# A change to a kernel

A Trainium2 kernel in raw Bass. Each change is traced through the code before it is run; then its result is given, and at the end why.

## The inputs

From the reference program:

~~~python
kernel_name = 'mk_prb_d4_jaxref_r8_578ae8'
~~~

The reference program's inputs, by name, type and shape:

~~~text
L0_attn_x: float32 [8, 512, 128]
L0_attn_Wq: float32 [128, 128]
L0_attn_bq: float32 [128]
L0_attn_Wk: float32 [128, 128]
L0_attn_bk: float32 [128]
L0_attn_Wv: float32 [128, 128]
L0_attn_bv: float32 [128]
L0_attn_temperature: float32 [16, 1, 1]
L0_ffn_w_gate: int32 [384, 128]
L0_ffn_w_up: int32 [384, 128]
L0_ffn_w_down: int32 [128, 384]
L1_attn_Wq: float32 [128, 128]
L1_attn_bq: float32 [128]
L1_attn_Wk: float32 [128, 128]
L1_attn_bk: float32 [128]
L1_attn_Wv: float32 [128, 128]
L1_attn_bv: float32 [128]
L1_attn_Wo: float32 [128, 128]
L1_attn_bo: float32 [128]
L1_ffn_r1_w: float32 [64, 134]
L1_ffn_r1_b: float32 [64]
L1_ffn_r2_w: float32 [32, 64]
L1_ffn_w_up: float32 [32, 512, 128]
L1_ffn_w_down: float32 [32, 128, 256]
L1_ffn_a_up: float32 [16, 256, 128]
L1_ffn_a_down: float32 [16, 128, 128]
L2_attn_Wq: float32 [128, 128]
L2_attn_Wk: float32 [128, 128]
L2_attn_Wv: float32 [128, 128]
L2_attn_Wm1: float32 [32, 128]
L2_attn_bm1: float32 [32]
L2_attn_Wm2: float32 [16, 32]
L2_attn_bm2: float32 [16]
L2_attn_Wproj: float32 [128, 128]
L2_attn_Wfc: float32 [512, 128]
L2_attn_Wcp: float32 [128, 512]
L2_ffn_w_g: float32 [8, 128]
L2_ffn_c_fc: float32 [8, 128, 512]
L2_ffn_c_proj: float32 [8, 512, 128]
L3_attn_Wq: float32 [128, 128]
L3_attn_Wk: float32 [128, 128]
L3_attn_Wv: float32 [128, 128]
L3_attn_Wb: float32 [128, 4]
L3_attn_conv_q_w: float32 [128, 4]
L3_attn_conv_k_w: float32 [128, 4]
L3_attn_conv_v_w: float32 [128, 4]
L3_attn_ms_w3: float32 [128, 3]
L3_attn_ms_w15: float32 [128, 15]
L3_attn_ms_w31: float32 [128, 31]
L3_attn_kernel_mix_w: float32 [96, 32]
L3_attn_channel_mixer_w: float32 [128, 128]
L3_attn_fusion_w1: float32 [140, 256]
L3_attn_fusion_b1: float32 [256]
L3_attn_fusion_w2: float32 [256, 12]
L3_attn_fusion_b2: float32 [12]
L3_attn_o_norm_w: float32 [32]
L3_attn_Wo: float32 [128, 128]
L3_ffn_v_first: float32 [4, 256, 128]
L3_ffn_capital_shares: float32 [3]
L3_ffn_ln1_w: float32 [128]
L3_ffn_ln1_b: float32 [128]
L3_ffn_ln2_w: float32 [128]
L3_ffn_ln2_b: float32 [128]
L3_ffn_Wr: float32 [128, 128]
L3_ffn_Wv: float32 [128, 128]
L3_ffn_Wo: float32 [128, 128]
L3_ffn_Ws: float32 [128, 128]
L3_ffn_K_rwkv: float32 [2, 128, 512]
L3_ffn_V_rwkv: float32 [2, 512, 128]
L3_ffn_conf_rwkv: float32 [2, 128]
L3_ffn_W1: float32 [128, 128]
L3_ffn_W2: float32 [128, 128]
L3_ffn_W3: float32 [128, 128]
L3_ffn_conf_trans: float32 [128]
L3_ffn_w_diff: float32 [128]
L3_ffn_W_aff: float32 [128, 3]
L3_ffn_W_bridge: float32 [128, 128]
~~~

## The kernel

This version passes the check below. Parts that the changes do not touch are left out, as marked.

~~~python
import itertools
from contextlib import ExitStack
import numpy as np
import concourse.bass as bass
from concourse import mybir
F32 = mybir.dt.float32
I32 = mybir.dt.int32
U32 = mybir.dt.uint32
BF16 = mybir.dt.bfloat16
F16 = mybir.dt.float16
ALU = mybir.AluOpType
ACT = mybir.ActivationFunctionType
AX = mybir.AxisListType
NB, T, C = 8, 512, 128
R = T // 128
# ... lines 16 to 22 left out
    def sb(self, name, shape, dt=F32):
        return self.ctx.enter_context(self.nc.sbuf_tensor(name, shape, dt))
# ... lines 25 to 38 left out
def layer_norm(nc, g, tag, src, dst, dst_T, scale=1.0, bias=None, by_row=False, ahead=None, again=False):
    ctx = ExitStack()
    with ctx:
# ... lines 42 to 51 left out
        with nc.Block(no_gpsimd_drain=True) as block:
# ... lines 53 to 81 left out
            def _(a):
                a.wait_ge(var_ready, 1)
                a.activation(std[:], var[:], ACT.Sqrt).then_inc(std_ready, 1)
                for b in range(NB):
# ... lines 86 to 91 left out
                    a.activation(out, turned_rows, ACT.Identity, scale=scale,
                                 bias=0.0 if bias is None else bias).then_inc(copied, 1)
# ... lines 94 to 117 left out
def load_heads(sp, rows, dst, b, half, order, sem):
# ... lines 119 to 129 left out
def load_rows(eng, rows, dst, sem):
# ... lines 131 to 133 left out
def attention0(nc, g, w, ahead):
    ctx = ExitStack()
    with ctx:
# ... lines 137 to 146 left out
        FIRST = 2
# ... lines 148 to 151 left out
        with c1:
# ... lines 153 to 161 left out
            with nc.Block(no_gpsimd_drain=True) as block:
# ... lines 163 to 171 left out
                def _(pe):
                    pe.wait_ge(g.a0_loaded, 7 * 16)
                    for b in range(FIRST):
# ... lines 175 to 179 left out
                        pe.matmul(ps[s][:, 2], Wq[:], g.XT[:, b], start=True, stop=True).then_inc(S["projected"], 1)
# ... lines 181 to 209 left out
                def _(a):
# ... lines 211 to 215 left out
                    for b in range(FIRST):
                        s = b % 2
                        a.wait_ge(S["projected"], b + 1)
                        a.activation(QT[:, b], ps[s][:, 2].rearrange("c (r p) -> c r p", r=R), ACT.Identity,
                                     bias=bq[:]).then_inc(S["q_read"], 1)
# ... lines 221 to 240 left out
        S = {n: g.sem(f"a0_{n}") for n in (
            "scores_ready", "max_ready", "exp_ready", "scale_ready", "used", "added",
            "k_made", "k_read", "v_made", "kv_ready", "q_made", "q_read", "parts_ready", "spilled")}
# ... lines 244 to 257 left out
        with nc.Block(no_gpsimd_drain=True) as block:
# ... lines 259 to 287 left out
            def _(v):
# ... lines 289 to 308 left out
                def take_k(n):
                    ps_p = next_bank(n - 1)
# ... lines 311 to 317 left out
                def take_v(n):
                    ps_p = next_bank(n - 1)
# ... lines 320 to 341 left out
            def _(a):
                def body(b, s, has_prev):
                    for u in range(NU):
                        rd, i, r, r1, q = unit(u)
                        if u == 25 and b + FIRST < NB:
                            a.wait_ge(S["q_made"], b + 1)
                            a.activation(QT[:, b + FIRST], next_bank(b)[:].rearrange("c (r p) -> c r p", r=R), ACT.Identity,
                                         bias=bq[:]).then_inc(S["q_read"], 1)
# ... lines 350 to 352 left out
                        for x in range(2):
                            m = a.activation(E[:, u % NE, x], bank(b, u)[:, x], ACT.Exp,
                                             bias=nmax[:, rd % 2, r1, x, q:q + 1], accum_out=Z[:, rd % 2, r1, x, q:q + 1])
# ... lines 356 to 358 left out
            def _(pe):
# ... lines 360 to 385 left out
                def next_rows(b, u):
                    ps_p, x = next_bank(b), g.XT[:, b + FIRST]
# ... lines 388 to 427 left out
def ffn0(nc, g, w, ahead):
    NH = 3
    ctx = ExitStack()
    with ctx:
# ... lines 432 to 439 left out
        S = {n: g.sem(f"f0_{n}") for n in ("weights", "gu", "sig", "h", "out", "added")}
        with nc.Block(no_gpsimd_drain=True) as block:
# ... lines 442 to 471 left out
            def _(a):
                for b in range(NB):
                    for n in range(NH):
# ... lines 475 to 478 left out
                        a.activation(sig[:, n], ps_g[:, n], ACT.Sigmoid).then_inc(S["sig"], 1)
# ... lines 480 to 505 left out
def projection1(nc, g, k, weights, weights_loaded, rows):
    W, bqk, bv, trig = weights
# ... lines 508 to 514 left out
    ps_p = [k.ps(f"a1_proj{i}", [128, T]) for i in range(4)]
    ps_v = k.ps("a1_proj_v", [128, T])
    S = {n: g.sem(f"a1p_{n}") for n in ("projected", "evicted", "v_done", "v_read", "mixed", "rotated", "rested", "cast")}
# ... lines 518 to 522 left out
    def product(pe, n):
        b, j = divmod(n, 5)
        x = g.XT[:, b]
        if j < 4:
# ... lines 527 to 529 left out
            pe.matmul(ps_p[i % 4][:], W[:, 2 * h + c], x, start=True, stop=True).then_inc(S["projected"], 1)
# ... lines 531 to 592 left out
         "rows": [[nc.alloc_semaphore(f"a1_rows{s}{hf}") for hf in range(2)] for s in range(2)]}
# ... lines 594 to 620 left out
def attend1(nc, g, A, P, batches, move, ahead, Y, got, weight):
    SCALE = float(1.0 / np.sqrt(HD))
    KR = HD * TERMS
    max_rows, V1, nmax, maxT, max_rest, max_parts, OZ, rZ, rZw, S = (P[n] for n in (
        "max_rows", "V1", "nmax", "maxT", "max_rest", "max_parts", "OZ", "rZ", "rZw", "sems"))
# ... lines 626 to 631 left out
    with ctx:
# ... lines 633 to 669 left out
        with nc.Block(no_gpsimd_drain=True) as block:
# ... lines 671 to 869 left out
            def _(pe):
# ... lines 871 to 894 left out
                NP, W = 2, 256
# ... lines 896 to 972 left out
                if ends:
# ... lines 974 to 977 left out
                    project(NB - 1, slice(0, 4), slot_bank(n)[:, 0]).then_inc(S["slot_made"], 1)
def top_two(v, P, hits, tops, rev, eq, rest, q):
# ... lines 980 to 982 left out
    src = P
    for n in range(2):
# ... lines 985 to 994 left out
        if n == 0:
            v.scalar_tensor_tensor(rest, hits[0], -1e30, P, ALU.mult, ALU.add)
            v.drain()
            src = rest
# ... lines 999 to 1016 left out
def turn_rows(nc, g, tag, src, dst, E, beside=None):
# ... lines 1018 to 1049 left out
def route1(nc, g, w, tops, idx_put, idx_get, ahead, A, weights, weights_loaded, rows):
    NE, CAP = 32, int(1.25 * NTOK / 32)
# ... lines 1052 to 1054 left out
    with ctx:
        k = Core(nc, ctx)
        NT = NB * R
        P = k.sb("f1_P", [128, NT, NE])
# ... lines 1059 to 1066 left out
        with c1:
# ... lines 1068 to 1082 left out
            with nc.Block(no_gpsimd_drain=True) as block:
# ... lines 1084 to 1101 left out
                    v.scalar_tensor_tensor(col(4), q[:], float(C), moment(2), ALU.mult, ALU.add).then_inc(S["sums"], 1)
# ... lines 1103 to 1118 left out
                def _(a):
# ... lines 1120 to 1124 left out
                    def hidden(b):
# ... lines 1126 to 1128 left out
                        a.activation(hT[:, b % 2], ps_h[b % 2][:], ACT.Gelu, bias=b1[:]).then_inc(S["h_ready"], 1)
                    for i in range(NG):
                        if i == 2:
                            a.wait_ge(S["sums"], 1)
                            for n in (1, 4):
                                c = stats[:, :, n:n + 1].rearrange("p t o -> p (t o)")
                                a.activation(c, c, ACT.Sqrt).then_inc(S["roots"], 1)
# ... lines 1136 to 1240 left out
        with c3:
# ... lines 1242 to 1269 left out
            small = ps_d[:, 0, 0].bitcast(I32)
# ... lines 1271 to 1451 left out
        rows = g.slots1.rearrange("(e p two) c -> e p two c", p=NTOK // 64 * 5 // 4, two=2)
# ... lines 1453 to 1457 left out
def experts1(nc, g, E, ye, stored):
    NE, CAP = 32, int(1.25 * NTOK / 32)
# ... lines 1460 to 1462 left out
    with ctx:
# ... lines 1464 to 1467 left out
        sg = k.sb("f1_sg", [128, 2, 3, CAP])
# ... lines 1469 to 1473 left out
        S = {n: g.sem(f"f1e_{n}") for n in ("x_turned", "xT_ready", "gu_done", "sg_ready", "h_ready", "y_done", "y_ready")}
        with nc.Block(no_gpsimd_drain=True) as block:
# ... lines 1476 to 1488 left out
            def _(pe):
# ... lines 1490 to 1509 left out
                def down_products(e):
# ... lines 1511 to 1513 left out
                    if e >= 2:
                        pe.wait_ge(S["y_ready"], e - 1)
                    for h in range(2):
                        for n, W in enumerate((down[:, s, 0], down[:, s, 1], adown[:, i, 0])):
                            m = pe.matmul(ps_y[0:HALF, e % 2, h * C:(h + 1) * C], hd[:, e % 2, n, h * HALF:(h + 1) * HALF],
                                          W, start=(n == 0), stop=(n == 2))
# ... lines 1520 to 1552 left out
            def _(a):
                def out(e):
# ... lines 1555 to 1557 left out
                    a.copy(ye[:, e % NL].rearrange("p h c -> p (h c)"), ps_y[0:HALF, e % 2, 0:2 * C]).then_inc(S["y_ready"], 1)
# ... lines 1559 to 1568 left out
            def _(pool):
                out_rows = g.outs1.rearrange("(e p two) c -> e p two c", p=HALF, two=2)
                for e in range(NE):
                    pool.wait_ge(S["y_ready"], e + 1)
                    pool.dma_start(out_rows[e], ye[:, e % NL]).then_inc(stored[e % NL], 16)
def layer1(nc, g, w):
    ctx = ExitStack()
    with ctx:
# ... lines 1577 to 1584 left out
        def load_weights(sp):
            for t, src in zip(weights, (w["L1_W"], w["L1_bqk"], w["L1_attn_bv"].unsqueeze(0).broadcast_to([128, C]),
                                        w["rope"])):
                sp.dma_start(t[:], src).then_inc(weights_loaded, 16)
# ... lines 1589 to 1591 left out
        P = attention_state1(nc, k)
# ... lines 1593 to 1626 left out
        def fetch(pool, m):
# ... lines 1628 to 1630 left out
            for i, (t, n) in enumerate(pairs[PER_HALF * (m - NB):PER_HALF * (m - NB) + PER_HALF]):
                pace(pool, m, i)
                pool.indirect_dma_start(
                    Y[:, n, t, :], None, g.outs1,
                    bass.IndirectOffsetOnAxis(ap=idx_get[n][:, t:t + 1], axis=0)).then_inc(got[t // R], 16)
# ... lines 1636 to 1638 left out
def route2(nc, g, w, tops, idx_put, mix, consts, loaded, scatter_first):
    NE, CAP = 8, int(1.25 * NTOK * 2 / 8)
    NT = NB * R
    KE = 2 * NE
    QUADS = NB // 4
    ctx = ExitStack()
    with ctx:
# ... lines 1646 to 1661 left out
        ps_p = k.ps("f2_ps_p", [128, NB, R, KE])
        S = {n: g.sem(f"f2_{n}") for n in ("scores_done", "scores_read", "scores_turned", "logits_ready",
                                           "hits_ready", "counted", "put_ready", "gap_ready", "exp_ready", "nbm2_ready",
                                           "hid_done", "hid_ready", "made", "taken")}
        with nc.Block(no_gpsimd_drain=True) as block:
# ... lines 1667 to 1671 left out
            def _(pe):
# ... lines 1673 to 1697 left out
                def hidden(b):
                    if b >= 2:
                        pe.wait_ge(S["hid_ready"], b - 1)
                    pe.matmul(ps_h[b % 2][:], mix["Wm1"][:], g.XT[:, b], start=True, stop=True).then_inc(S["hid_done"], 1)
# ... lines 1702 to 1780 left out
            def _(a):
                def hidden(b):
                    a.wait_ge(S["hid_done"], b + 1)
                    a.activation(hid[:, b % 2], ps_h[b % 2][:], ACT.Relu, bias=mix["bm1"][:]).then_inc(S["hid_ready"], 1)
# ... lines 1785 to 1788 left out
                for b in range(NB):
# ... lines 1790 to 1796 left out
                    for n, name in enumerate(("v", "q", "k", "gk", "keep")):
                        a.wait_ge(S["made"], 4 * b + min(n, 3) + 1)
                        out, src = mix[name][:, b], ps_x[min(n, 3)][:]
# ... lines 1800 to 1806 left out
def experts_and_scan2(nc, g, w, mix, yT, first, bufs, weights_at, put, ahead, stored):
    NE, CAP = 8, int(1.25 * NTOK * 2 / 8)
# ... lines 1809 to 1820 left out
    with ctx:
# ... lines 1822 to 1833 left out
        S = {n: g.sem(f"f2m_{n}") for n in ("x_turned", "xT_ready", "h_done", "r_ready", "h_ready", "y_done", "y_ready",
# ... lines 1835 to 1838 left out
        with nc.Block(no_gpsimd_drain=True) as block:
# ... lines 1840 to 1863 left out
            def _(pool):
                for t in range(TILES):
                    pool.wait_ge(S["y_ready"], t + 1)
# ... lines 1867 to 1873 left out
            def _(pe):
# ... lines 1875 to 1924 left out
                def down_products(t):
                    pe.wait_ge(S["h_ready"], t + 1)
                    if t:
                        pe.wait_ge(S["y_ready"], t)
# ... lines 1929 to 1953 left out
            def _(a):
# ... lines 1955 to 1972 left out
                def out(t):
# ... lines 1974 to 1976 left out
                    a.copy(ye[:, t % 2].rearrange("p h c -> p (h c)"), ps_y[:, 0:2 * C]).then_inc(S["y_ready"], 1)
# ... lines 1978 to 2051 left out
        S = {n: g.sem(f"{tag}_{n}") for n in ("k_spread", "v_spread", "expanded", "k_read", "kv_done", "scanned", "state_ready", "picked",
                                           "y_read")}
# ... lines 2054 to 2153 left out
def finish2(nc, g, weights, weights_loaded, yT, Y, got, stored, weight):
# ... lines 2155 to 2157 left out
    with ctx:
# ... lines 2159 to 2161 left out
        sq = k.sb("a2_sq", [128, 2, R, C])
# ... lines 2163 to 2165 left out
        ps_p = k.ps("a2_ps_p", [128, T])
        ps_f = [k.ps(f"a2_ps_f{i}", [128, T]) for i in range(3)]
        ps_m = [k.ps(f"a2_ps_m{i}", [128, T]) for i in range(2)]
        S = {n: g.sem(f"a2m_{n}") for n in ("y_done", "p_done", "p_read", "sq_ready", "y_added", "f_done",
                                            "f_read", "h_ready", "m_steps", "m_done", "m_added")}
        with nc.Block(no_gpsimd_drain=True) as block:
# ... lines 2172 to 2181 left out
            def _(pe):
                def project(b):
                    if b >= 2:
                        pe.wait_ge(S["y_added"], b - 1)
                        pe.wait_ge(S["sq_ready"], b - 1)
# ... lines 2187 to 2192 left out
                    pe.matmul(ps_p[:], Wp[:], yT[:, b], start=True, stop=True).then_inc(S["p_done"], 1)
# ... lines 2194 to 2223 left out
            def _(a):
                def taken(b):
# ... lines 2226 to 2228 left out
                    a.copy(ypT[:, b % 2], ps_p[:]).then_inc(S["p_read"], 1)
# ... lines 2230 to 2232 left out
                    a.activation(sq[:, b % 2].rearrange("p r c -> p (r c)"), ps_y[b % 2][:], ACT.Square
                                 ).then_inc(S["sq_ready"], 1)
# ... lines 2235 to 2248 left out
            def _(v):
# ... lines 2250 to 2258 left out
                def add_y(b):
                    v.wait_ge(S["sq_ready"], b + 1)
                    v.tensor_tensor(g.X[:, b], g.X[:, b], ps_y[b % 2][:].rearrange("p (r c) -> p r c", r=R), ALU.add)
                    v.tensor_reduce(ms[:, b % 2], sq[:, b % 2], AX.X, ALU.add).then_inc(S["y_added"], 1)
# ... lines 2263 to 2280 left out
def layer2(nc, g, w):
    ctx = ExitStack()
    with ctx:
# ... lines 2284 to 2295 left out
        consts = [kr.sb("f2_wg", [C, 32]), kr.sb("f2_rev", [128, 8]), kr.sb("f2_base", [128, 16]), kr.sb("f2_less", [128, 128])]
        consts_loaded = k.sem("f2_consts_loaded")
        def load_consts(sp):
            sp.dma_start(token[:], w["L2_token"]).then_inc(consts_loaded, 16)
            for t, src in zip(consts, (w["L2_wg32"], w["rev32"][:, 24:32], w["L2_base16"], w["L2_less"])):
                sp.dma_start(t[:], src).then_inc(consts_loaded, 16)
# ... lines 2302 to 2356 left out
def ffn3(nc, g, w, E3, scatter, ahead):
    ctx = ExitStack()
    with ctx:
# ... lines 2360 to 2369 left out
        with c1:
# ... lines 2371 to 2373 left out
            W = km.sb("f3_W", [C, 5, C])
            def load_weights(sp):
                sp.wait_ge(g.ln_cols_loaded, 16)
                sp.dma_start(W[:], w["L3_mix"]).then_inc(mix_loaded, 16)
                for t, src in zip(weights, (w["L3_bidw"], w["L3_ffn_capital_shares"].unsqueeze(0).broadcast_to([128, 3]),
                                            w["rev32"][:, 29:32], w["L3_W13"], w["L3_steps"], w["L3_part"], w["L2_less"])):
                    sp.dma_start(t[:], src).then_inc(weights_loaded, 16)
# ... lines 2381 to 2388 left out
            with nc.Block(no_gpsimd_drain=True) as block:
                @block.tensor
                def _(pe):
                    def inputs(b):
# ... lines 2393 to 2396 left out
                        pe.matmul(ps_r[i][:], W[:, 0], x, start=True, stop=True).then_inc(S["r_done"], 1)
                        pe.matmul(ps_v[i][:], W[:, 1], x, start=True, stop=True).then_inc(S["v_done"], 1)
# ... lines 2399 to 2408 left out
                    pe.matmul(ps_o[0][:, 0:C], W[:, 3], W[:, 4], start=True, stop=True).then_inc(S["w_done"], 1)
# ... lines 2410 to 2416 left out
                def _(a):
                    for b in range(NB):
# ... lines 2419 to 2422 left out
                        a.activation(rg[:, i], ps_r[i][:], ACT.Sigmoid).then_inc(S["r_ready"], 1)
                        a.wait_ge(S["s_done"], b + 1)
                        a.activation(SG[:, b], ps_s[i][:], ACT.Sigmoid).then_inc(S["sg_ready"], 1)
# ... lines 2426 to 2455 left out
def route3(nc, g, weights, weights_loaded, SG, HT, E3, scatter, ahead):
    NT = NB * R
    ctx = ExitStack()
    with ctx:
        k = Core(nc, ctx)
        bidw, cap, rev, W, steps, part, less = weights
# ... lines 2462 to 2467 left out
        sums, posn = k.sb("f3_sums", [128, NB, 2]), k.sb("f3_posn", [128, NT, 2])
# ... lines 2469 to 2471 left out
        ps_b = k.ps("f3_ps_b", [128, NT, 7])
        ps_g = [k.ps(f"f3_ps_g{i}", [C, T]) for i in range(2)]
        ps_y = [k.ps(f"f3_ps_y{i}", [128, T]) for i in range(2)]
        ps_p, ps_n = k.ps("f3_ps_p", [128, NB, R, 2]), k.ps("f3_ps_n", [128, 2])
        S = {n: g.sem(f"f3r_{n}") for n in ("bids_done", "conf_ready", "hits_ready", "counted", "put_ready", "g_done", "g_ready",
                                            "y_done", "y_added")}
        with nc.Block(no_gpsimd_drain=True) as block:
# ... lines 2479 to 2487 left out
            def _(pe):
# ... lines 2489 to 2492 left out
                def up(b):
                    if b >= 2:
                        pe.wait_ge(S["g_ready"], b - 1)
                    pe.matmul(ps_g[b % 2][:], W[:, 0], HT[:, b], start=True, stop=True).then_inc(S["g_done"], 1)
# ... lines 2497 to 2527 left out
            def _(a):
                a.wait_ge(S["bids_done"], NB)
                a.activation(conf[:], ps_b[:, :, 0:4], ACT.Sigmoid).then_inc(S["conf_ready"], 1)
            @block.vector
            def _(v):
# ... lines 2533 to 2556 left out
                v.tensor_tensor(bid[:], bid[:], ps_b[:, :, 4:7], ALU.add)
# ... lines 2558 to 2584 left out
                v.tensor_copy(count[:], ps_n[:, 0:1])
                v.drain()
                v.tensor_scalar(passed[:], steps[:], count[:, 0:1], float(TILE3), ALU.is_lt, ALU.mult)
# ... lines 2588 to 2590 left out
                v.tensor_tensor(posn[:], ps_p[:].rearrange("p b r e -> p (b r) e"),
                                base[:].unsqueeze(1).broadcast_to([128, NT, 2]), ALU.add)
                v.tensor_scalar(second[:], steps[:], base[:, 1:2], 128.0, ALU.is_ge, ALU.mult)
# ... lines 2594 to 2598 left out
                v.tensor_copy(E3["rows"][:], second[:])
# ... lines 2600 to 2613 left out
def tiles3(nc, g, w, E3):
    NF = 4
    ctx = ExitStack()
    with ctx:
        k = Core(nc, ctx)
        xe, wk = E3["xe"], E3["wk"]
        scale, bias = g.ln_cols[:, 2:3], g.ln_cols[:, 3:4]
# ... lines 2621 to 2626 left out
        S = {n: g.sem(f"f3t_{n}") for n in ("x_turned", "xT_ready", "h_done", "relu_ready", "h_ready", "y_done", "y_ready")}
        out_rows = g.outs1[0:TILES3 * TILE3].rearrange("(n p q) c -> n p (q c)", p=128, q=R)
        with nc.Block(no_gpsimd_drain=True) as block:
            @block.sync
            def _(sp):
                for t in range(TILES3):
# ... lines 2633 to 2635 left out
                    if t:
                        sp.wait_ge(S["y_ready"], t)
# ... lines 2638 to 2640 left out
                sp.wait_ge(S["y_ready"], t + 1)
# ... lines 2642 to 2648 left out
            def _(pe):
# ... lines 2650 to 2665 left out
                def down_products(t):
                    pe.wait_ge(S["h_ready"], NF * t + NF)
                    if t >= 2:
                        pe.wait_ge(S["y_ready"], t - 1)
# ... lines 2670 to 2683 left out
            def _(a):
                def scaled(t):
# ... lines 2686 to 2688 left out
                    a.activation(xT[:, t % 2], ps_x[t % 2][:], ACT.Identity, scale=scale, bias=bias
                                 ).then_inc(S["xT_ready"], 1)
                def out(t):
# ... lines 2692 to 2694 left out
                    a.copy(ye[:, t % 2].rearrange("p q c -> p (q c)"), ps_y[t % 2][:]).then_inc(S["y_ready"], 1)
# ... lines 2696 to 2714 left out
def layer3(nc, g, w, out):
    k = Core(nc, ExitStack())
    NC3 = T // 32
    with k.ctx:
        E3 = {"put": k.sb("f3_put", [128, NB * R], U32), "get": k.sb("f3_get", [128, NB * R], U32),
              "rows": k.sb("f3_weight_rows", [128, TILES3], U32), "weight": k.sb("f3_weight", [128, NB * R]),
# ... lines 2721 to 2723 left out
        def scatter(pool, t):
            pool.indirect_dma_start(
                g.slots1, bass.IndirectOffsetOnAxis(ap=E3["put"][:, t:t + 1], axis=0),
# ... lines 2727 to 2734 left out
        def fetch(pool, t):
            pool.indirect_dma_start(
                E3["wk"][:, t % 3], None, w["L3_KV"],
                bass.IndirectOffsetOnAxis(ap=E3["rows"][:, t:t + 1], axis=0)).then_inc(E3["wl"][t % 3], 16)
# ... lines 2739 to 2741 left out
                load(sp, t)
        def first_weights(pool):
            pool.wait_ge(put, 16 * NB * R)
            for t in range(3):
                fetch(pool, t)
        E3["load"], E3["fetch"] = load, fetch
# ... lines 2748 to 2766 stand in the diff
            ffn3(nc, g, w, E3, scatter, load_consts)
            g.recycle_sems()
            chunk_inputs3(nc, g, consts, consts_loaded, VT, G, MK2, spill, mats, scatter_rest)
        MS, OT = k.sb("a3_MS", [C, NB, T]), k.sb("a3_OT", [C, NB, T])
        flat = g.XW[:].rearrange("p b r c -> p (b r c)")
        E3["xe"] = flat[:, 0:2 * R * C].rearrange("p (s q c) -> p s q c", s=2, q=R)
        E3["wk"] = flat[:, 2 * R * C:2 * R * C + 3 * 8 * 128].rearrange("p (s x) -> p s x", s=3)
        recurrence3(nc, g, w, VT, G, taps, MS, MK2, OT, spill, mats, invs, first_rows, first_weights)
# ... lines 2775 to 2782 left out
def tap_sum(v, VT, taps, D, b, s):
    x, tap = VT[:, b, PAD3 - s:PAD3 - s + T], taps[:, 18 + MS3 - 1 - s:18 + MS3 - s]
    if s == MIXED3:
        return v.tensor_scalar(D[:, b], x, tap, None, ALU.mult)
    return v.scalar_tensor_tensor(D[:, b], x, tap, D[:, b], ALU.mult, ALU.add)
def load_chunks3(sp, spill, ring, b, sem):
    ka, vk = ring
    s = b % RING3
    sp.dma_start(vk[:, s].rearrange("p a t -> p (a t)"), spill["vk"][b]).then_inc(sem, 16)
    sp.dma_start(ka[:, s].rearrange("p a t -> p (a t)"), spill["ka"][b]).then_inc(sem, 16)
def chunk_inputs3(nc, g, consts, consts_loaded, VT, G, MK2, spill, mats, beside):
    NC3 = T // 32
    ctx = ExitStack()
# ... lines 2796 to 2807 stand in the diff
        ps_b = k.ps("a3_ps_b", [C, T])
# ... lines 2809 to 2815 stand in the diff
        NSP = 7 * 16
        NLD = 9 * 16
        with nc.Block(no_gpsimd_drain=True) as block:
            @block.sync
            def _(sp):
                def spill_chunks(b):
# ... lines 2822 to 2834 left out
                    sp.dma_start(spill["q"][b], y[:, s, 0]).then_inc(spilled[s], 16)
                    sp.dma_start(spill["vk"][b], vk[:, s].rearrange("p a t -> p (a t)")).then_inc(spilled[s], 16)
                spill_chunks(NB - 1)
                for s in range(2):
                    sp.wait_ge(spilled[s], NB // 2 * NSP)
            @block.gpsimd
            def _(pool):
# ... lines 2842 to 2847 stand in the diff
                    for j in (3, 2, 1, 0):
                        m = pe.matmul(ps_p[n][:, 3 - j:T], We[:, n, j], g.XT[:, b, 0:T - 3 + j], start=(j == 3),
                                      stop=(j == 0))
                    m.then_inc(S["proj_done"], 1)
                def gate(b):
                    if b:
                        pe.wait_ge(S["roots_ready"], b)
                    pe.matmul(ps_b[:], W[:, 3], g.XT[:, b], start=True, stop=True).then_inc(S["beta_done"], 1)
                def sums(b):
# ... lines 2857 to 2870 stand in the diff
                        cs = slice(32 * n, 32 * n + 32)
                        for h in range(4):
                            hs = slice(32 * h, 32 * h + 32)
                            m = pe.matmul(out[hs, cs], left[hs, cs], right[hs, cs], start=True, stop=True)
                    return m
                def quads_a(b):
# ... lines 2877 to 2884 left out
                for n in range(3):
                    m = pe.matmul(ps_n[:, n // 2, (n % 2) * C:(n % 2) * C + C], MKT[:, n], CM[:], start=True, stop=True)
                m.then_inc(S["mk_done"], 1)
                pe.wait_ge(S["we_ready"], 1)
                proj(0, 0)
                proj(0, 1)
# ... lines 2891 to 2897 stand in the diff
                    if b + 1 < NB:
                        proj(b + 1, 0)
                    if b:
                        quads_l(b - 1)
                    if b + 1 < NB:
                        proj(b + 1, 1)
                    spread(b)
                    if b + 1 < NB:
                        gate(b + 1)
                quads_a(NB - 1)
                quads_l(NB - 1)
# ... lines 2909 to 2918 stand in the diff
                    sigmoid(b, 1)
                    a.wait_ge(S["beta_done"], b + 1)
                    if b:
                        a.wait_ge(S["hc_ready"], b)
                    a.activation(beta[:], ps_b[:], ACT.Sigmoid).then_inc(S["beta_ready"], 1)
                    a.wait_ge(S["y_ready"], 3 * b + 2)
                    if b:
                        a.wait_ge(S["sums_done"], b)
                    a.activation(sq[:], y[:, s], ACT.Square).then_inc(S["sq_ready"], 1)
                    sigmoid(b, 2)
# ... lines 2929 to 2941 stand in the diff
                    v.tensor_tensor(A[:, s].rearrange("p (n e) -> p n e", e=32),
                                    ps_a[:].rearrange("p (n e) -> p n e", e=32),
                                    low[:].unsqueeze(1).broadcast_to([128, NC3, 32]), ALU.mult
                                    ).then_inc(S["a_masked"], 1)
                def mask_l(b):
                    s = b % 2
# ... lines 2948 to 2952 left out
                SIZE, OFF = (3, 15, 31), (0, 3, 18)
                tap_steps = [(n, s) for n in (2, 1, 0) for s in range(min(SIZE[n], MIXED3))]
                def tap(n, s):
                    col = OFF[n] + SIZE[n] - 1 - s
                    if n == 2:
                        v.tensor_scalar(G[:, s], MK[:, n], taps[:, col:col + 1], None, ALU.mult)
                    else:
                        v.scalar_tensor_tensor(G[:, s], MK[:, n], taps[:, col:col + 1], G[:, s], ALU.mult, ALU.add)
# ... lines 2961 to 2967 stand in the diff
                for n in range(3):
                    m = v.tensor_copy(MK[:, n], ps_n[:, n // 2, (n % 2) * C:(n % 2) * C + C])
                m.then_inc(S["mk_read"], 1)
                v.drain()
                v.tensor_copy(MK2[:], MK[:, 2])
                for b in range(NB):
                    s = b % 2
                    if b >= 2:
                        v.wait_ge(spilled[s], b // 2 * NSP)
                        v.wait_ge(S["a_done"], b - 1)
# ... lines 2978 to 2986 stand in the diff
                    v.wait_ge(S["roots_ready"], b + 1)
                    v.reciprocal(rs[:], nrm[:]).then_inc(S["rs_ready"], 1)
                    v.wait_ge(S["beta_ready"], b + 1)
                    v.drain()
                    v.tensor_tensor(vb[:], VT[:, b, PAD3:PAD3 + T], beta[:], ALU.mult)
                    if b:
                        mask_l(b - 1)
                    v.wait_ge(S["spread_done"], b + 1)
                    v.tensor_tensor(y[:, s], y[:, s], ps_n[:], ALU.mult).then_inc(S["normed"], 1)
# ... lines 2996 to 3004 left out
def recurrence3(nc, g, w, VT, G, taps, MS, MK2, OT, spill, mats, invs, first_rows, first_weights):
# ... lines 3006 to 3010 left out
    with ctx:
# ... lines 3012 to 3017 left out
        both = k.sb("a3_M_BT", [128, NG * CH * CH])
# ... lines 3019 to 3028 left out
        with c1:
# ... lines 3030 to 3050 left out
            with nc.Block(no_gpsimd_drain=True) as block:
# ... lines 3052 to 3086 left out
                def _(pe):
                    heads = [slice(32 * h, 32 * h + 32) for h in range(4)]
# ... lines 3089 to 3096 left out
                    def solve(i):
# ... lines 3098 to 3104 left out
                        for n in range(8):
                            cs = slice(256 * p + 32 * n, 256 * p + 32 * n + 32)
# ... lines 3107 to 3110 left out
                    def step_matrices(i):
# ... lines 3112 to 3117 left out
                        for n in range(8):
                            cs = slice(256 * p + 32 * n, 256 * p + 32 * n + 32)
# ... lines 3120 to 3166 left out
                def _(v):
                    def tap(products):
                        for s, b in products:
                            if b % 2 == 0:
                                v.drain()
                            m = tap_sum(v, VT, taps, D, b, s)
                            if s == MS3 - 1:
                                m.then_inc(S["tapped"], 1)
                    for b in range(NB):
                        tap_sum(v, VT, taps, D, b, MIXED3)
# ... lines 3177 to 3187 left out
                    tap(late[:LEAD])
# ... lines 3189 to 3207 left out
        S = {n: g.sem(f"a3s_{n}") for n in ("out_read", "conv_done")}
# ... lines 3209 to 3261 left out
def fusion3(nc, g, w, VT, MS, OT, E3, out_rows):
    NH = 4 * R
    ctx = ExitStack()
    with ctx:
# ... lines 3266 to 3275 left out
        prod, sq = k.sb("a3f_wprod", [128, 3, T]), k.sb("a3f_sq", [128, T])
# ... lines 3277 to 3287 left out
        S = {n: g.sem(f"a3d_{n}") for n in (
            "loaded", "wo_ready", "turned", "br_ready", "F_ready", "F_turned", "FT_ready", "h_done", "h_ready", "l_done",
            "l_read", "diff_ready", "exp_ready", "o_ready", "sq_ready", "ss_ready", "root_ready", "on_ready", "o_turned", "oT_ready",
            "y_done", "y_read", "x_done")}
# ... lines 3292 to 3300 left out
        with nc.Block(no_gpsimd_drain=True) as block:
            @block.sync
            def _(sp):
                for t, src in ((W1x, w["L3_W1x"]), (W1f, w["L3_W1f"]), (b1, w["L3_b1"]), (W2, w["L3_W2"]),
                               (b2, w["L3_attn_fusion_b2"].unsqueeze(0).broadcast_to([128, 12])), (nw, w["L3_nw"]),
                               (Wo, w["L3_attn_Wo"])):
                    sp.dma_start(t[:], src).then_inc(S["loaded"], 16)
# ... lines 3308 to 3312 left out
            def _(pool):
                for i, s in enumerate(E3["stored"]):
                    pool.wait_ge(s, (TILES3 + 1 - i) // 2 * 16)
                for t in range(NB * R):
                    pool.indirect_dma_start(
                        Y[:, t], None, g.outs1,
                        bass.IndirectOffsetOnAxis(ap=E3["get"][:, t:t + 1], axis=0)).then_inc(got[t // R], 16)
# ... lines 3320 to 3391 left out
            def _(a):
# ... lines 3393 to 3404 left out
                def hidden(b):
# ... lines 3406 to 3408 left out
                    for c in range(2):
                        m = a.activation(hid[:, c].rearrange("f (r p) -> f r p", r=R), by_row(ps_h[:, c]), ACT.Gelu,
                                         bias=b1[:, c:c + 1])
# ... lines 3412 to 3415 left out
                def squares(b):
# ... lines 3417 to 3419 left out
                    a.activation(sq[:], o[:, b % 3], ACT.Square).then_inc(S["sq_ready"], 1)
                def roots(b):
# ... lines 3422 to 3424 left out
                    a.activation(root[:], ss[:], ACT.Sqrt, scale=1.0 / 32).then_inc(S["root_ready"], 1)
# ... lines 3426 to 3452 left out
            def _(v):
# ... lines 3454 to 3491 left out
                def square_sums(b):
                    v.wait_ge(S["sq_ready"], b + 1)
                    if b:
                        v.wait_ge(S["root_ready"], b)
                    v.tensor_reduce(ss[:], heads(sq[:]), AX.X, ALU.add)
# ... lines 3497 to 3533 left out
def build(nc, w, out):
    ctx = ExitStack()
    with ctx:
# ... lines 3537 to 3540 left out
        g.XT = g.sb("XT", [C, NB, T])
# ... lines 3542 to 3553 left out
        g.a0_weights = [first.sb(f"a0_w{n}", [C, C]) for n in "qkv"] + [
# ... lines 3555 to 3561 left out
        zeros = fills.sb("zeros", [128, 1280])
# ... lines 3563 to 3566 left out
        with nc.Block(no_gpsimd_drain=True) as block:
            @block.vector
            def _(v):
                v.memset(zeros[:], 0.0).then_inc(zeroed, 1)
# ... lines 3571 to 3576 left out
            def _(sp):
                for i in range(4):
                    bs = slice(2 * i, 2 * i + 2)
# ... lines 3580 to 3583 left out
                for t, src in ((Wq[:], w["L0_attn_Wq"]), (Wk[:], w["L0_attn_Wk"]), (Wv[:], w["L0_attn_Wv"]),
# ... lines 3585 to 3588 left out
                    sp.dma_start(t, src).then_inc(g.a0_loaded, 16)
                sp.wait_ge(loaded, 16)
            @block.scalar
            def _(a):
                a.wait_ge(zeroed, 1)
                a.activation(g.unit_root[:], zeros[:, 0:1], ACT.Sqrt)
        def zero_rows(sp, rows, width):
            flat = rows.rearrange("(p n) c -> p (n c)", p=128)
            for i in range(flat.shape[1] // width):
                sp.dma_start(flat[:, i * width:(i + 1) * width], zeros[:, 0:width]).then_inc(g.slots_zeroed, 16)
# ... lines 3599 to 3606 left out
        def beside_first_projection(sp):
            zero_rows(sp, g.slots1, 1280)
            sp.dma_start(g.ln_cols[:], w["L3_ln"]).then_inc(g.ln_cols_loaded, 16)
            for t, n in zip(g.f0_weights, ("L0_wgT", "L0_wuT", "L0_wdT")):
                sp.dma_start(t[:], w[n]).then_inc(g.f0_loaded, 16)
        run = {
            "ln0": lambda: layer_norm(nc, g, "0", g.X, g.XN, g.XT, by_row=True, ahead=beside_first_norm),
            "a0": lambda: attention0(nc, g, w, beside_first_projection),
            "f0": lambda: ffn0(nc, g, w, beside_first_ffn),
            "ln1": lambda: layer_norm(nc, g, "1", g.X, g.XN, g.XT, by_row=True),
# ... lines 3617 to 3628 left out
def layout(inputs):
# ... lines 3630 to 3632 left out
    a["L0_temp_rows"] = np.repeat(a["L0_attn_temperature"].reshape(H0, 1), HD, axis=0)
    a["L0_wgT"] = a["L0_ffn_w_gate"].T
    a["L0_wuT"] = a["L0_ffn_w_up"].T
    a["L0_wdT"] = a["L0_ffn_w_down"].T.reshape(3, 128, C).transpose(1, 0, 2).reshape(128, 3 * C)
    swap = np.arange(C) ^ 1
    q, k_ = a["L1_attn_Wq"].T, a["L1_attn_Wk"].T
    a["L1_W"] = np.stack([q, q[:, swap], k_, k_[:, swap], a["L1_attn_Wv"].T], axis=1)
    bq, bk = a["L1_attn_bq"], a["L1_attn_bk"]
    a["L1_bqk"] = np.stack([bq, bq[swap], bk, bk[swap]], axis=1)
    wo = np.zeros((4, 2, 32, C), f)
    wo[:, :, 0:16] = a["L1_attn_Wo"].T.reshape(2, 2, 2, 16, C).transpose(0, 2, 1, 3, 4).reshape(4, 2, 16, C)
    a["L1_Wo"] = wo.transpose(0, 2, 1, 3).reshape(128, 2, C)
    a["ones_row"] = np.ones((1, H0, T), mybir.dt.np(BF16))
    inv = (f(1.0) / (f(10000.0) ** (np.arange(0, HD, 2, dtype=f) / f(HD)))).astype(f)
    ang = np.repeat(np.arange(T, dtype=f)[:, None] * inv[None, :], 2, axis=1).T.astype(f)
    sign = np.where(np.arange(HD) % 2 == 0, -1.0, 1.0).astype(f)[:, None]
    rope = np.stack([np.tile(np.cos(ang), (H0, 1)), np.tile(np.sin(ang) * sign, (H0, 1))], axis=1).astype(f)
    a["rope"] = rope.reshape(128, 2, 128, R).transpose(0, 1, 3, 2).reshape(128, 2, T)
    turned = [(np.arange(C) - 32 * n) % C for n in range(4)]
    a["L2_W"] = np.stack([a["L2_attn_Wk"].T[:, turned[3]], a["L2_attn_Wv"].T[:, turned[1]], a["L2_attn_Wq"].T], axis=1)
    a["L2_Wm1"] = a["L2_attn_Wm1"].T
    a["L2_bm1"] = a["L2_attn_bm1"].reshape(32, 1)
    a["L2_Wm2"] = np.stack([a["L2_attn_Wm2"].T[:, turned[n] // HD] for n in (3, 3)], axis=1)
    a["L2_bm2"] = np.stack([a["L2_attn_bm2"][turned[n] // HD] for n in (3, 3)], axis=1)
    row = np.arange(128)
# ... lines 3658 to 3665 left out
    a["L2_Wcp"] = a["L2_attn_Wcp"].T.reshape(4, 128, C).transpose(1, 0, 2)
    a["L1_r1a"] = a["L1_ffn_r1_w"].T[:C]
    a["L1_r1b"] = a["L1_ffn_r1_w"].T[C:]
    a["L1_b1"] = a["L1_ffn_r1_b"].reshape(64, 1)
# ... lines 3670 to 3672 left out
    same = part[:, None] % 32 == part[None, :] % 32
    a["fold"] = same.astype(f)
    a["L1_base_row"] = np.tile((np.arange(32) * int(1.25 * NTOK / 32)).astype(f), (128, 1))
    a["L1_up"] = a["L1_ffn_w_up"].transpose(0, 2, 1).reshape(32, C, 4, 128)
    a["L1_down"] = a["L1_ffn_w_down"].transpose(0, 2, 1).reshape(32, 2, 128, C).transpose(0, 2, 1, 3)
    a["L1_aup"] = a["L1_ffn_a_up"].transpose(0, 2, 1).reshape(16, C, 2, 128)
    a["L1_adown"] = a["L1_ffn_a_down"].transpose(0, 2, 1).reshape(16, 128, 1, C)
    a["L2_wg32"] = np.zeros((C, 32), f)
    a["L2_wg32"][:, 0:8] = a["L2_ffn_w_g"].T
    a["L2_token"] = (4 * part[:, None] + np.arange(4)[None, :] + 512 * np.arange(8)[:, None, None]).transpose(1, 0, 2)
    a["L2_token"] = a["L2_token"].reshape(128, 32).astype(f)
    a["L2_less"] = (part[:, None] < part[None, :]).astype(f)
    a["L2_base16"] = np.tile((np.arange(16) % 8 * int(1.25 * NTOK * 2 / 8)).astype(f), (128, 1))
    a["L2_proj"] = a["L2_ffn_c_proj"].reshape(8, 4, 128, C).transpose(0, 2, 1, 3)
    a["L3_ln"] = np.stack([a["L3_ffn_ln1_w"], a["L3_ffn_ln1_b"], a["L3_ffn_ln2_w"], a["L3_ffn_ln2_b"]], axis=1)
    a["L3_mix"] = np.stack([a["L3_ffn_Wr"], a["L3_ffn_Wv"], a["L3_ffn_Wo"], a["L3_ffn_Ws"].T, a["L3_ffn_W2"]], axis=1)
    a["L3_bidw"] = np.concatenate([a["L3_ffn_conf_rwkv"].T, a["L3_ffn_conf_trans"][:, None],
                                   a["L3_ffn_w_diff"][:, None], a["L3_ffn_W_aff"]], axis=1)
    a["L3_KV"] = np.concatenate([a["L3_ffn_K_rwkv"].reshape(2 * C, 4 * 128),
                                 a["L3_ffn_V_rwkv"].reshape(2, 4, 128, C).transpose(0, 2, 1, 3).reshape(2 * 128, 4 * C)], axis=1)
    a["L3_steps"] = np.tile((512 * np.arange(9)).astype(f), (128, 1))
    a["L3_part"] = part[:, None].astype(f)
    a["L3_W13"] = np.stack([a["L3_ffn_W1"], a["L3_ffn_W3"]], axis=1)
    head = np.arange(128) // 32
# ... lines 3697 to 3705 stand in the diff
    for n in range(3):
        for ch in range(C):
# ... lines 3708 to 3714 stand in the diff
    a["L3_W1f"][:, 0:12] = w1[C:]
    a["L3_W1f"] = a["L3_W1f"].reshape(64, 256)
    a["L3_b1"] = a["L3_attn_fusion_b1"].reshape(2, 128).T
    a["L3_W2"] = a["L3_attn_fusion_w2"].reshape(2, 128, 12).transpose(1, 0, 2)
    a["L3_nw"] = a["L3_attn_o_norm_w"][c32].reshape(128, 1)
    return {n: np.ascontiguousarray(v) for n, v in a.items()}
# ... lines 3721 to 3731 left out
~~~

## The check

Each version is built for the chip and then run in the instruction-level simulator with its race detector on. The run must end, and the outputs must be finite and agree with the reference within bounds. A version can fail by a data race, a semaphore race, a deadlock, NaN or inf, wrong values, a read of memory that it has not written, or a refusal by the build. The simulator fills memory that was never written with NaN and refuses most reads of bytes that still belong to an earlier tile.

## Change 1, to the kernel above

~~~diff
--- before.py
+++ after.py
@@ -2748,19 +2748,19 @@
         VT = k.sb("a3_VT", [C, NB, PAD3 + T])
         spill = {n: nc.dram_tensor(f"a3_spill_{n}", (NB, 128, m * T), F32, kind="Internal").ap()
                  for n, m in (("q", 1), ("ka", 2), ("vk", 2))}
-        taps = k.sb("a3_taps", [C, 3 + 15 + 31])
+        taps = k.sb("a3_taps", [C, 3 + 15 + 31 + 4])
         MK2 = k.sb("a3_MK2", [C, C])
         G = k.sb("a3_G", [C, MIXED3, C])
         mats = nc.dram_tensor("a3_mats", (NB, 4, NC3, 32, 32), F32, kind="Internal").ap()
         invs = nc.dram_tensor("a3_invs", (NB, 4, NC3, 32, 32), F32, kind="Internal").ap()
         kw = Core(nc, ExitStack())
         with kw.ctx:
-            consts = [kw.sb("a3_W", [C, 4, C]), kw.sb("a3_cwr", [128, 3, 4, C]), kw.sb("a3_MKT", [C, 3, C]),
-                      kw.sb("a3_CM", [C, C]), taps, kw.sb("a3_hm", [128, 32]), kw.sb("a3_sp", [64, 128]),
+            consts = [kw.sb("a3_W", [C, 4, C]), kw.sb("a3_cwr", [128, 2, 4, C]), kw.sb("a3_MKT", [C, 3, C]),
+                      kw.sb("a3_CM", [C, C]), taps, kw.sb("a3_hm", [128, 32]), kw.sb("a3_sp", [128, 2, 128]),
                       kw.sb("a3_low", [128, 32]), kw.sb("a3_incl", [128, 32])]
             consts_loaded = nc.alloc_semaphore("a3_consts_loaded")
             def load_consts(sp):
-                for t, src in zip(consts, (w["L3_Wqkvb"], w["L3_cwr"].unsqueeze(0).broadcast_to([128, 3, 4, C]), w["L3_MKT"],
+                for t, src in zip(consts, (w["L3_Wqkvb"], w["L3_cwr"].unsqueeze(0).broadcast_to([128, 2, 4, C]), w["L3_MKT"],
                                            w["L3_attn_channel_mixer_w"], w["L3_taps"], w["L3_hm"], w["L3_sp"],
                                            w["L3_low"], w["L3_incl32"])):
                     sp.dma_start(t[:], src).then_inc(consts_loaded, 16)
@@ -2796,12 +2796,13 @@
     with ctx:
         k = Core(nc, ctx)
         W, cwr, MKT, CM, taps, hm, sp8, low, incl = consts
-        We = k.sb("a3_We", [C, 3, 4, C])
+        We = k.sb("a3_We", [C, 2, 4, C])
+        vc = k.sb("a3_vc", [C, T])
         MK = k.sb("a3_MK", [C, 3, C])
-        small = k.sb("a3_small", [64, 1])
+        small = k.sb("a3_small", [128, 1])
         sg, y, sq = k.sb("a3_sg", [C, 3, T]), k.sb("a3_y", [C, 2, 2, T]), k.sb("a3_sq", [C, 2, T])
         beta, kb, vb = (k.sb(f"a3_{n}", [C, T]) for n in ("beta", "kb", "vb"))
-        nrm, rs = k.sb("a3_nrm", [64, T]), k.sb("a3_rs", [64, T])
+        nrm, rs = k.sb("a3_nrm", [128, T // 2]), k.sb("a3_rs", [128, T // 2])
         ka, vk = k.sb("a3_ka", [C, 2, 2, T]), k.sb("a3_vk", [C, 2, 2, T])
         A = k.sb("a3_A", [128, 2, T])
         ps_p = [k.ps(f"a3_ps_p{i}", [C, T]) for i in range(3)]
@@ -2809,7 +2810,7 @@
         ps_n = k.ps("a3_ps_n", [C, 2, T])
         ps_a, ps_l = k.ps("a3_ps_a", [128, T]), k.ps("a3_ps_l", [128, T])
         S = {n: g.sem(f"a3a_{n}") for n in (
-            "mk_done", "mk_read", "we_ready", "proj_done", "beta_done", "beta_ready", "sig_ready", "y_ready", "sq_ready",
+            "mk_done", "mk_read", "we_ready", "proj_done", "v_summed", "beta_done", "beta_ready", "sig_ready", "y_ready", "sq_ready",
             "sums_done", "roots_ready", "rs_ready", "spread_done", "normed", "kb_ready", "hc_ready", "a_done", "l_done",
             "a_masked", "l_masked")}
         spilled = [g.sem(f"a3a_spilled{i}") for i in range(2)]
@@ -2842,6 +2843,10 @@
                 beside(pool)
             @block.tensor
             def _(pe):
+                def proj_v(b):
+                    if b:
+                        pe.wait_ge(S["v_summed"], b)
+                    pe.matmul(ps_p[2][:], W[:, 2], g.XT[:, b], start=True, stop=True).then_inc(S["proj_done"], 1)
                 def proj(b, n):
                     if b:
                         pe.wait_ge(S["y_ready"], 3 * b - 2 + n)
@@ -2857,14 +2862,18 @@
                     pe.wait_ge(S["sq_ready"], b + 1)
                     pe.wait_ge(S["beta_ready"], b + 1)
                     for n in range(2):
-                        m = pe.matmul(ps_b[32 * n:32 * n + 32, :], hm[:], sq[:, n], start=True, stop=True)
+                        for h in range(2):
+                            i = 2 * n + h
+                            m = pe.matmul(ps_b[32 * i:32 * i + 32, 0:T // 2], hm[:], sq[:, n, h * T // 2:(h + 1) * T // 2],
+                                          start=True, stop=True)
                     m.then_inc(S["sums_done"], 1)
                 def spread(b):
                     pe.wait_ge(S["rs_ready"], b + 1)
                     pe.wait_ge(S["normed"], b)
                     for n in range(2):
-                        rows = slice(32 * n, 32 * n + 32)
-                        m = pe.matmul(ps_n[:, n], sp8[rows], rs[rows], start=True, stop=True)
+                        rows = slice(64 * n, 64 * n + 64)
+                        for h in range(2):
+                            m = pe.matmul(ps_n[:, n, h * T // 2:(h + 1) * T // 2], sp8[rows, h], rs[rows], start=True, stop=True)
                     m.then_inc(S["spread_done"], 1)
                 def quads(b, out, left, right):
                     for n in range(NC3):
@@ -2891,7 +2900,7 @@
                 gate(0)
                 pe.wait_ge(S["mk_read"], 1)
                 for b in range(NB):
-                    proj(b, 2)
+                    proj_v(b)
                     if b:
                         quads_a(b - 1)
                     sums(b)
@@ -2909,10 +2918,13 @@
             @block.scalar
             def _(a):
                 def sigmoid(b, n):
-                    a.wait_ge(S["proj_done"], 3 * b + n + 1)
+                    if n == 2:
+                        a.wait_ge(S["v_summed"], b + 1)
+                    else:
+                        a.wait_ge(S["proj_done"], 3 * b + n + 1)
                     if b:
                         a.wait_ge(S["y_ready"], 3 * b - 2 + n)
-                    a.activation(sg[:, n], ps_p[n][:], ACT.Sigmoid).then_inc(S["sig_ready"], 1)
+                    a.activation(sg[:, n], vc[:] if n == 2 else ps_p[n][:], ACT.Sigmoid).then_inc(S["sig_ready"], 1)
                 for b in range(NB):
                     s = b % 2
                     sigmoid(b, 0)
@@ -2929,13 +2941,19 @@
                     a.wait_ge(S["sums_done"], b + 1)
                     if b:
                         a.wait_ge(S["rs_ready"], b)
-                    a.activation(nrm[:], ps_b[0:64, :], ACT.Sqrt, bias=small[:]).then_inc(S["roots_ready"], 1)
+                    a.activation(nrm[:], ps_b[:, 0:T // 2], ACT.Sqrt, bias=small[:]).then_inc(S["roots_ready"], 1)
             @block.vector
             def _(v):
                 def gated(b, n):
                     v.wait_ge(S["sig_ready"], 3 * b + n + 1)
                     dst = VT[:, b, PAD3:PAD3 + T] if n == 2 else y[:, b % 2, n]
-                    v.tensor_tensor(dst, sg[:, n], ps_p[n][:], ALU.mult).then_inc(S["y_ready"], 1)
+                    v.tensor_tensor(dst, sg[:, n], vc[:] if n == 2 else ps_p[n][:], ALU.mult).then_inc(S["y_ready"], 1)
+                def sum_taps(b, s):
+                    tap = taps[:, 52 - s:53 - s]
+                    if s == 0:
+                        v.wait_ge(S["proj_done"], 3 * b + 3)
+                        return v.tensor_scalar(vc[:], ps_p[2][:], tap, None, ALU.mult)
+                    return v.scalar_tensor_tensor(vc[:, s:T], ps_p[2][:, 0:T - s], tap, vc[:, s:T], ALU.mult, ALU.add)
                 def mask_a(b):
                     s = b % 2
                     v.wait_ge(S["a_done"], b + 1)
@@ -2961,7 +2979,7 @@
                 v.memset(VT[:, :, 0:PAD3], 0.0)
                 v.memset(small[:], 1e-6)
                 v.wait_ge(consts_loaded, NLD)
-                for n in range(3):
+                for n in range(2):
                     m = v.tensor_tensor(We[:, n], cwr[:, n], W[:, n].unsqueeze(1).broadcast_to([C, 4, C]), ALU.mult)
                 m.then_inc(S["we_ready"], 1)
                 v.wait_ge(S["mk_done"], 1)
@@ -2978,9 +2996,17 @@
                         v.wait_ge(S["l_done"], b - 1)
                     gated(b, 0)
                     gated(b, 1)
-                    v.drain()
-                    for n, t in tap_steps[5 * b:5 * b + 5]:
-                        tap(n, t)
+                    sum_taps(b, 0)
+                    v.drain()
+                    steps = tap_steps[5 * b:5 * b + 5]
+                    for i in range(3):
+                        if i < len(steps):
+                            tap(*steps[i])
+                        m = sum_taps(b, i + 1)
+                        v.drain()
+                    m.then_inc(S["v_summed"], 1)
+                    for step in steps[3:]:
+                        tap(*step)
                     if b:
                         mask_a(b - 1)
                     gated(b, 2)
@@ -3697,9 +3723,12 @@
     a["L3_Wqkvb"] = np.stack([a["L3_attn_Wq"], a["L3_attn_Wk"], a["L3_attn_Wv"], a["L3_attn_Wb"][:, head]], axis=1)
     c32 = np.arange(128) % 32
     a["L3_low"] = -(c32[:, None] > np.arange(32)[None, :]).astype(f)
-    a["L3_cwr"] = np.stack([a[f"L3_attn_conv_{n}_w"].T for n in "qkv"], axis=0)
+    a["L3_cwr"] = np.stack([a[f"L3_attn_conv_{n}_w"].T for n in "qk"], axis=0)
     a["L3_hm"] = (head[:, None] == np.arange(32)[None, :]).astype(f)
-    a["L3_sp"] = np.tile(a["L3_hm"].T, (2, 1))
+    a["L3_sp"] = np.zeros((2, 2, 32, 2, C), f)
+    for h in range(2):
+        a["L3_sp"][:, h, :, h] = a["L3_hm"].T
+    a["L3_sp"] = a["L3_sp"].reshape(128, 2, C)
     a["L3_incl32"] = (c32[:, None] <= np.arange(32)[None, :]).astype(f)
     a["L3_eye32"] = (c32[:, None] == np.arange(32)[None, :]).astype(f)
     mkt = np.zeros((3, C, C), f)
@@ -3708,7 +3737,8 @@
             h, m = divmod(n * C + ch, 96)
             mkt[n, 32 * h:32 * h + 32, ch] = a["L3_attn_kernel_mix_w"][m]
     a["L3_MKT"] = mkt.transpose(1, 0, 2)
-    a["L3_taps"] = np.concatenate([a["L3_attn_ms_w3"], a["L3_attn_ms_w15"], a["L3_attn_ms_w31"]], axis=1)
+    a["L3_taps"] = np.concatenate([a["L3_attn_ms_w3"], a["L3_attn_ms_w15"], a["L3_attn_ms_w31"],
+                                   a["L3_attn_conv_v_w"]], axis=1)
     w1 = a["L3_attn_fusion_w1"]
     a["L3_W1x"] = w1[:C]
     a["L3_W1f"] = np.zeros((2, 32, 256), f)
~~~

### Trace

1. Hunks in order.
   - `taps` grows from 49 to 53 columns. `a3_cwr` shrinks from 3 to 2 kernels. `a3_sp` goes from [64,128] to [128,2,128].
   - `We` shrinks to 2 kernels and `vc` [C,T] is new. `small` is [128,1]; `nrm` and `rs` are [128,256].
   - Semaphore `v_summed` is new.
   - `proj_v` is new and writes `ps_p[2]`.
   - `sums` writes four quadrants of `ps_b`, columns 0:256. `spread` uses K=64 and two column halves per bank of `ps_n`.
   - The loop calls `proj_v(b)` in place of `proj(b, 2)`.
   - ScalarE: `sigmoid(b, 2)` waits on `v_summed` and reads `vc`; the Sqrt covers 128 partitions.
   - VectorE: `gated(b, 2)` reads `vc`, `sum_taps` is new, the `We` loop has 2 trips, and the tap steps are interleaved with drains.
   - Host: `L3_cwr`, `L3_sp` and `L3_taps` change.

2. Space. `cwr` gives back 2048 bytes per partition, `We` 2048, `nrm` and `rs` 1024 each. `vc` takes 2048, `sp` 512 more, `taps` 16 more. The net is a decrease. PSUM is untouched: 3 `ps_p`, 1 `ps_b`, 2 for `ps_n`, then `ps_a` and `ps_l`, 8 banks.

3. Is the convolution the same sum? The old code used weight j with x shifted right by 3-j: `ps_p[n][:, 3 - j:T]` from `g.XT[:, b, 0:T - 3 + j]`. The new one adds `ps_p[2][:, 0:T - s]` into `vc[:, s:T]` with column `52 - s`. The new columns are 49..52 = 3+15+31 onward, so s=0 takes weight 3, s=3 takes column 49, weight 0. That is j = 3-s. `We` scaled output channels, and `vc` has output channels on partitions, so a [C,1] scalar is the same factor. `conv_v_w` must be (C,4), since its `.T` was stacked and broadcast as [4,C]. The old taps keep columns 0..48.

4. Operand legality of `sum_taps`. `scalar_tensor_tensor` takes one PSUM input, one SBUF input and an SBUF pointer scalar. The Trainium skill's PSUM page allows a VectorE instruction one PSUM tensor input, which is met. Both SBUF operands start at partition 0.

5. Order inside VectorE on `vc`. At b=0: `gated(0,0)`, `gated(0,1)`, `sum_taps(0, 0)` after `proj_done` >= 3, drain, tap, sum 1, drain, tap, sum 2, drain, tap, sum 3, drain, two taps, then `gated(0, 2)`. Every read-modify-write of `vc` has a drain after the preceding one. Sum 0 writes all T columns, so the NaN fill is never read. Is `m` the right instruction at `m.then_inc(S["v_summed"], 1)`? It is rebound only by `m = sum_taps(b, i + 1)`, so it names s=3; the increment fires with that completion, and the earlier sums were drained before it. ScalarE therefore sees columns 0..2 finished as well.

6. Does VectorE overwrite `vc` for b+1 while ScalarE reads it? `gated(b, 2)` waits `sig_ready` >= 3b+3, which is the sigmoid reading `vc`; the next `sum_taps` comes later in the same queue. VectorE's own read in `gated(b, 2)` is followed by the drain ahead of the `vb` product. Closed.

7. `ps_p[2]` reuse. `proj_v(b)` waits `v_summed` >= b, set by the last tap of b-1; earlier taps are drained, and no ScalarE line reads this bank any more (`vc[:] if n == 2`). At b=0 no wait is needed, as the bank is fresh. At b=7 it waits for 7, reached in trip 6.

8. Counts. `proj_done`: proj(0,0)=1, proj(0,1)=2, proj_v(0)=3, proj(1,0)=4, proj(1,1)=5, proj_v(1)=6, up to 24. `sigmoid(b,0)` wants 3b+1, `sigmoid(b,1)` 3b+2, `sum_taps` 3b+3, all in that order from one queue. `y_ready` still rises 3 per trip.

9. Was the removed wait `y_ready` >= 3b in `proj(b, 2)` covering something else? It followed `mask_a(b-2)` in VectorE order. `quads_a(b-1)` writes `ps_a`; its waits are left out. Its operands for b-1 (normed `y`, `kb`) are made after `mask_a(b-2)` in VectorE trip b-1, so any wait for those operands covers the same fact. For `quads_l(b-1)`, `mask_l(b-2)` stands before the `normed` product likewise.

10. Deadlock, trip b=1. PE: `proj_v(1)` needs `v_summed` 1, which needs only proj_v(0) and the two gates. `sums(1)` needs `sq_ready` 2, which follows `y_ready` 5, needing sigmoids on proj(1,0) and proj(1,1), issued in trip 0. VectorE at `sum_taps(1, 0)` needs `proj_done` 6, ahead of `sums(1)` in the PE queue. ScalarE reaches `sigmoid(1, 2)` after Square; VectorE reaches `v_summed` 2 without needing that sigmoid. No cycle appears; the last trip has the same shape.

11. The tap steps. Five per trip, the first three interleaved, the remainder in `steps[3:]`. `if i < len(steps)` handles short or empty trips while the sums still run. None is dropped. Within five consecutive steps G rows would repeat only if `MIXED3` were tiny; its value is in left-out lines, but 5 steps over 8 trips matches 15+15+3 = 33. Between batches there are drains.

12. Norm path. `ps_b` rows 32i..32i+31, i = 2n+h, get `hm` times half h of `sq[:, n]`. i=3 lands at partition 96 with 32 columns, a valid column tile by the Trainium skill's TensorE page. Each `start=True` clears only its own quadrant, and nothing accumulates. All 128 rows by 256 columns are written, and Sqrt reads exactly those; rows past head 3 are 0 plus 1e-6, finite after the reciprocal. `small` has 128 rows, all memset.

13. Spread. For n=1 the rows are 64..127 and K=64 starts at 64 on both operands. Host: `a["L3_sp"][:, h, :, h] = a["L3_hm"].T` fills block (n,h) for column choice h and zero elsewhere. So `sp8[rows, h].T @ rs[rows]` selects half h of tensor n. Output `ps_n[:, n, h*256:...]` is within one bank. A second `start` clears bits, not the first half's data. Could two row tiles hit one bank at once, the skill's PSUM warning? n=0 uses bank 0 and n=1 uses bank 1, so not within `spread`; the last K=128 work goes to other banks.

14. Reuse of `ps_b`, `nrm` and `rs`. `sums(b)` waits `beta_ready` b+1, gate(b+1) waits `roots_ready` b+1, Sqrt waits `rs_ready` b, and the reciprocal follows the previous `spread_done` wait. All survive. `rs` is [128,256], matching.

15. Loads. There are still nine constants, so `NLD = 9 * 16` holds; `proj_v` reads `W[:, 2]` after `we_ready`, which follows the VectorE load wait. One added semaphore is far from evident pressure, though the pool's size is not printed.

16. Weighing: no fault found. The riskiest new access is ScalarE reading `vc`, closed by `a.wait_ge(S["v_summed"], b + 1)` with the drains before the last tap. The forecast is a pass, with small doubt from the unprinted quad waits.

Verdict before the run: it passes the check (chance of passing: 91 in 100).

### Result

The version passed the check.

## Why change 1 passed

A near version failed with a data race:

~~~text
PsumBankConflict: PSUM bank conflict (core 0): PE WRITE(a3_ps_n) and the earlier PE WRITE(a3_ps_n) both use PSUM bank 4, partitions 0-31, and nothing orders them: the earlier instruction is PE instruction #6274 and engine PE is only synchronized with PE instructions through #6265. PSUM collision: two Tensor Engine matmuls from different row tiles (stationary operands at SBUF partitions 0 and 32, tiling mode 32x128) write the same PSUM bank quadrant (partitions 0-127 and 0-127) without ordering. The PE array runs different row tiles of one tiling mode concurrently; on trn2 this is NRT error 1004 (PSUM_COLLISION) at 4 or more fp32 columns per matmul and silently wrong sums at 1-2 columns.
[cut]
~~~

From that version to this one (the hunks that bear on the fault; 2 others are left out):

~~~diff
--- before.py
+++ after.py
@@ -2757,5 +2757,5 @@
         with kw.ctx:
             consts = [kw.sb("a3_W", [C, 4, C]), kw.sb("a3_cwr", [128, 2, 4, C]), kw.sb("a3_MKT", [C, 3, C]),
-                      kw.sb("a3_CM", [C, C]), taps, kw.sb("a3_hm", [128, 32]), kw.sb("a3_sp", [128, 128]),
+                      kw.sb("a3_CM", [C, C]), taps, kw.sb("a3_hm", [128, 32]), kw.sb("a3_sp", [128, 2, 128]),
                       kw.sb("a3_low", [128, 32]), kw.sb("a3_incl", [128, 32])]
             consts_loaded = nc.alloc_semaphore("a3_consts_loaded")
@@ -2863,7 +2863,8 @@
                     pe.wait_ge(S["beta_ready"], b + 1)
                     for n in range(2):
-                        for r in range(R):
-                            m = pe.matmul(ps_b[32 * r:32 * r + 32, n * 128:(n + 1) * 128], hm[:],
-                                          sq[:, n, r * 128:(r + 1) * 128], start=True, stop=True)
+                        for h in range(2):
+                            i = 2 * n + h
+                            m = pe.matmul(ps_b[32 * i:32 * i + 32, 0:T // 2], hm[:], sq[:, n, h * T // 2:(h + 1) * T // 2],
+                                          start=True, stop=True)
                     m.then_inc(S["sums_done"], 1)
                 def spread(b):
@@ -2871,7 +2872,7 @@
                     pe.wait_ge(S["normed"], b)
                     for n in range(2):
-                        for r in range(R):
-                            rows = slice(32 * r, 32 * r + 32)
-                            m = pe.matmul(ps_n[:, n, r * 128:(r + 1) * 128], sp8[rows], rs[rows, n], start=True, stop=True)
+                        rows = slice(64 * n, 64 * n + 64)
+                        for h in range(2):
+                            m = pe.matmul(ps_n[:, n, h * T // 2:(h + 1) * T // 2], sp8[rows, h], rs[rows], start=True, stop=True)
                     m.then_inc(S["spread_done"], 1)
                 def quads(b, out, left, right):
@@ -3726,5 +3726,8 @@
     a["L3_cwr"] = np.stack([a[f"L3_attn_conv_{n}_w"].T for n in "qk"], axis=0)
     a["L3_hm"] = (head[:, None] == np.arange(32)[None, :]).astype(f)
-    a["L3_sp"] = np.tile(a["L3_hm"].T, (4, 1))
+    a["L3_sp"] = np.zeros((2, 2, 32, 2, C), f)
+    for h in range(2):
+        a["L3_sp"][:, h, :, h] = a["L3_hm"].T
+    a["L3_sp"] = a["L3_sp"].reshape(128, 2, C)
     a["L3_incl32"] = (c32[:, None] <= np.arange(32)[None, :]).astype(f)
     a["L3_eye32"] = (c32[:, None] == np.arange(32)[None, :]).astype(f)
~~~

The easiest place to break is `spread`. It contracts slices of `sp8` and `rs` that start at different partitions, and each start is a separate PE row tile. The Trainium skill's PSUM page says two TensorE writes from different row tiles must not reach one bank and quadrant at once, and queue order does not prevent it.

Here `rows = slice(64 * n, 64 * n + 64)` ties the row tile to `n`, and `n` also picks the bank in `ps_n[:, n, ...]`. Rows 0 to 63 write only the first `ps_n` bank, and rows 64 to 127 only the second. Both `h` matmuls of a bank use the same row tile. The half is chosen by the zero blocks of `sp8[rows, h]`, not by another partition start.

The near version ran `for r in range(R)` with `rows = slice(32 * r, 32 * r + 32)` into `ps_n[:, n, r * 128:(r + 1) * 128]`, so four row tiles shared each bank. The message names `a3_ps_n`, bank 4, stationary partitions 0 and 32, and mode 32x128. That fits `r` = 0 and 1 at `n` = 0, since three `ps_p` banks and `ps_b` take 0 to 3. Disjoint columns did not help. The 64-row form on a chip is not run.

The trace in hindsight. Step 13 decided it: it asked whether two row tiles could meet in one bank and closed that by the `n`-to-bank pairing. The final step instead called `vc` the riskiest access.

Step 10 is false in "The last trip has the same shape" as b=1. At b=7 VectorE also waits for `spilled[s]` at 3 * NSP and for `a_done` and `l_done` at 6, and PE issues no further `proj` or `gate`. Quads 5 finish their PE issue in trip 6, so those two counts close.

Step 11 is a guess in "matches 15+15+3 = 33": `MIXED3` is unprinted, and the printed limit is 5 * 8 = 40 steps. Step 9 rested on the left-out waits of `quads_a` and `quads_l`, and step 15 on an unprinted semaphore pool. The pass settles these for the build and simulator only.

To carry over. When a small-K matmul is split over partition slices, list for each PSUM bank and quadrant the start partitions of the stationary operands that write it. Different row tiles of one tiling mode need different banks or quadrants, or real ordering, even when their columns are disjoint.
